# A change to a kernel

A Trainium2 kernel in Tile. Each change is traced through the code before it is run; then its result is given, and at the end why.

## The inputs

From the reference program:

~~~python
kernel_name = 'mk_seq_postln_d1_jaxref_r4_9e87a6'
_drawn_inputs = setup_inputs
def setup_inputs(seed: int=0):
    np.random.seed(seed)
    _w = jnp.asarray
    def _L0_attn_setup():
        import jax, jax.numpy as jnp
        import numpy as np
        B, T, C = (64, 64, 256)
        N_HEAD, HEAD_SIZE, KV_RANK = (16, 64, 128)
        BLOCK_SIZE = 64
        key = jax.random.key(seed)
        ks = jax.random.split(key, 5)
        HD = N_HEAD * HEAD_SIZE
        def init(k, shape):
            fan_in = shape[0]
            bound = 1.0 / np.sqrt(fan_in)
            return jax.random.uniform(k, shape, jnp.float32, -bound, bound)
        return {'x': jax.random.normal(ks[0], (B, T, C), jnp.float32), 'w_kv_down': init(ks[1], (C, KV_RANK)), 'w_kv_up': init(ks[2], (KV_RANK, 2 * HD)), 'w_q': init(ks[3], (C, HD)), 'w_out': init(ks[4], (HD, C))}
    _L0_attn_in = _L0_attn_setup()
    def _L0_ffn_setup():
        import jax, jax.numpy as jnp
        import numpy as np
        DIM = 256
        NUM_EXPERTS = 8
        HIDDEN = 1024
        CAP_FACTOR = 2.0
        B, S = (4, 512)
        key = jax.random.key(seed)
        ks = jax.random.split(key, 6)
        scale_r = 1.0 / np.sqrt(DIM)
        scale_1 = 1.0 / np.sqrt(DIM)
        scale_2 = 1.0 / np.sqrt(HIDDEN)
        return {'x': jax.random.normal(ks[0], (B, S, DIM), dtype=jnp.float32), 'router_w': jax.random.uniform(ks[1], (NUM_EXPERTS, DIM), jnp.float32, -scale_r, scale_r), 'w1': jax.random.uniform(ks[2], (NUM_EXPERTS, DIM, HIDDEN), jnp.float32, -scale_1, scale_1), 'b1': jax.random.uniform(ks[3], (NUM_EXPERTS, HIDDEN), jnp.float32, -scale_1, scale_1), 'w2': jax.random.uniform(ks[4], (NUM_EXPERTS, HIDDEN, DIM), jnp.float32, -scale_2, scale_2), 'b2': jax.random.uniform(ks[5], (NUM_EXPERTS, DIM), jnp.float32, -scale_2, scale_2)}
    _L0_ffn_in = _L0_ffn_setup()
    _d = {'L0_attn_x': _L0_attn_in['x'], 'L0_attn_w_kv_down': _L0_attn_in['w_kv_down'], 'L0_attn_w_kv_up': _L0_attn_in['w_kv_up'], 'L0_attn_w_q': _L0_attn_in['w_q'], 'L0_attn_w_out': _L0_attn_in['w_out'], 'L0_ffn_router_w': _L0_ffn_in['router_w'], 'L0_ffn_w1': _L0_ffn_in['w1'], 'L0_ffn_b1': _L0_ffn_in['b1'], 'L0_ffn_w2': _L0_ffn_in['w2'], 'L0_ffn_b2': _L0_ffn_in['b2']}
    _x0 = _d['L0_attn_x']
    _d['L0_attn_x'] = jax.random.normal(jax.random.fold_in(jax.random.key(seed), 1), (8, 1024, 256), dtype=_x0.dtype)
    del _x0
    return _d
def setup_inputs(seed=0):
    import zlib
    import numpy as np
    out = dict(_drawn_inputs(seed))
    spreads = {}
    factors = {'L0_attn_w_kv_down': 3.317,
     'L0_attn_w_kv_up': 3.225,
     'L0_attn_w_q': 8.0,
     'L0_attn_w_out': 3.342,
     'L0_ffn_b1': 8.0,
     'L0_ffn_b2': 8.0}
    for name, (base, spread) in spreads.items():
        noise = np.random.default_rng([zlib.crc32(name.encode()), seed]).standard_normal(out[name].shape)
        drawn = base * np.exp(spread * noise) if base else spread * noise
        out[name] = jnp.asarray(drawn.astype(out[name].dtype))
    for name, factor in factors.items():
        out[name] = (out[name] * factor).astype(out[name].dtype)
    return out
~~~

## The kernel

This version passes the check below.

~~~python
import math
import numpy as np
import concourse.bacc as bacc
import concourse.bass as bass
import concourse.tile as tile
from concourse import mybir
from concourse.bass import ts
from concourse.bass_isa import ReduceOp
from concourse.bass_utils import run_bass_kernel_spmd
from concourse.masks import make_identity
from concourse._compat import with_exitstack
F32 = mybir.dt.float32
F32R = mybir.dt.float32r
F16 = mybir.dt.float16
BF16 = mybir.dt.bfloat16
I32 = mybir.dt.int32
AF = mybir.ActivationFunctionType
ALU = mybir.AluOpType
AX = mybir.AxisListType
PSUM = bass.MemoryType.PSUM
DRAM = bass.MemoryType.DRAM
P = 128
EPS = 1e-5
TCKW = {}
EB = 5
EB1 = 3
DLY = 7
HI_DVE = ()
HI_POOL = ()
AB = 4
TOK_AT = 2
BB = 4
P16B = (2, 2)
PTB = (2, 3)
ORDER = (0, 4, 1, 5, 2, 6, 3, 7)
class Split:
    def __init__(self, hi, lo):
        self.hi, self.lo = hi, lo
    def __getitem__(self, key):
        return Split(self.hi[key], self.lo[key])
def mm3(nc, out, w, x, first=True, last=True):
    nc.tensor.matmul(out, lhsT=w.hi, rhs=x.hi, start=first, stop=False)
    nc.tensor.matmul(out, lhsT=w.hi, rhs=x.lo, start=False, stop=False)
    nc.tensor.matmul(out, lhsT=w.lo, rhs=x.hi, start=False, stop=last)
@with_exitstack
def attention_phase(ctx, tc, x, w_down, w_up, w_q, w_out, router_w, x1_d, acc_d, cst):
    nc = tc.nc
    NB, T, C = x.shape
    R = w_down.shape[1]
    HD = w_q.shape[1]
    D = 64
    NPAIR = HD // P
    NQ = T // P
    NCK = C // P
    NG = NQ // 2
    E = router_w.shape[0]
    LN_P = 15 * math.log(2.0)
    wp = ctx.enter_context(tc.tile_pool(name="wp", bufs=1))
    sb = ctx.enter_context(tc.tile_pool(name="sb", bufs=2))
    sm = ctx.enter_context(tc.tile_pool(name="sm", bufs=2))
    ps_s = ctx.enter_context(tc.tile_pool(name="ps_s", bufs=2, space=PSUM))
    ps_y = ctx.enter_context(tc.tile_pool(name="ps_y", bufs=1, space=PSUM))
    ps_m = ctx.enter_context(tc.tile_pool(name="ps_m", bufs=2, space=PSUM))
    ident = cst["ident"]
    mask = wp.tile([P, T], BF16, tag="mask", name="mask")
    nc.gpsimd.memset(mask, 0.0)
    nc.gpsimd.affine_select(
        mask[:, T - P :], mask[:, T - P :], pattern=[[-1, P]], compare_op=ALU.is_ge, fill=1e30, base=0, channel_multiplier=1
    )
    wmax = wp.tile([P, 1], F32, tag="wmax", name="wmax")
    def split_weight(name, src, rows, cols, step):
        hi = wp.tile([P, rows, cols], F32R, tag=name + "h", name=name + "h")
        lo = wp.tile([P, rows, cols], F32R, tag=name + "l", name=name + "l")
        for r in range(rows):
            for c in range(0, cols, step):
                t = sb.tile([P, step], F32, tag="e", name=f"{name}_{r}_{c}", bufs=EB)
                nc.sync.dma_start(t, src[ts(r, P), c : c + step])
                nc.vector.tensor_copy(hi[:, r, c : c + step], t)
                nc.vector.tensor_tensor(lo[:, r, c : c + step], t, hi[:, r, c : c + step].bitcast(F32), ALU.subtract)
        return Split(hi, lo)
    wd = split_weight("wd", w_down, NCK, R, R)
    dram = ctx.enter_context(tc.tile_pool(name="wdram", bufs=1, space=DRAM))
    NGR = NPAIR // 2
    wqk_d = [dram.tile([P, 2, 3, P], F32R, tag=f"wqk{p}", name=f"wqk_d{p}") for p in range(NPAIR)]
    wo_d = [dram.tile([P, 2, C], F32R, tag=f"wo{p}", name=f"wo_d{p}") for p in range(NPAIR)]
    wv_d = [dram.tile([P, 2, 256], F32R, tag=f"wv{g}", name=f"wv_d{g}") for g in range(NGR)]
    wmaxs = wp.tile([P, NGR], F32, tag="wmaxs", name="wmaxs")
    def store_split(dst, srcs, name, mx=None):
        n = sum(w for _, w in srcs)
        t = sb.tile([P, n], F32, tag="e", name="ws" + name, bufs=EB)
        o = 0
        for src, w in srcs:
            nc.sync.dma_start(t[:, o : o + w], src)
            o += w
        hl = sb.tile([P, 2, n], F32R, tag="A", name="wh" + name, bufs=AB)
        nc.scalar.copy(hl[:, 0, :], t)
        nc.vector.tensor_tensor(hl[:, 1, :], t, hl[:, 0, :].bitcast(F32), ALU.subtract)
        if mx is not None:
            nc.vector.tensor_reduce(mx, t, AX.X, ALU.max, apply_absolute_value=True)
        nc.gpsimd.dma_start(dst.rearrange("p s n -> p (s n)").bitcast(F32), hl.rearrange("p s n -> p (s n)").bitcast(F32))
    for p in range(NPAIR):
        srcs = [(w_q[ts(c, P), ts(p, P)], P) for c in range(NCK)] + [(w_up[:, ts(p, P)], P)]
        store_split(wqk_d[p].rearrange("p s k n -> p s (k n)"), srcs, f"qk{p}")
        store_split(wo_d[p], [(w_out[ts(p, P), :], C)], f"o{p}")
        if p % 2 == 0:
            g = p // 2
            store_split(wv_d[g], [(w_up[:, HD + g * 256 : HD + (g + 1) * 256], 256)], f"v{g}", wmaxs[:, g : g + 1])
    def fetch(d, tag, shape, name):
        t = sb.tile(shape, F32R, tag=tag, name=name)
        r = "p s k n -> p (s k n)" if len(shape) == 4 else "p s n -> p (s n)"
        nc.scalar.dma_start(t.rearrange(r).bitcast(F32), d.rearrange(r).bitcast(F32))
        return Split(t[:, 0], t[:, 1])
    def fetch_qk(b, p, st):
        st["wqk", p] = fetch(wqk_d[p], "wqk", [P, 2, 3, P], f"wqk{b}_{p}")
    def fetch_o(b, p, st):
        st["wo", p] = fetch(wo_d[p], "wo", [P, 2, C], f"wo{b}_{p}")
    def fetch_v(b, g, st):
        st["wv", g] = fetch(wv_d[g], "wv", [P, 2, 256], f"wv{b}_{g}")
    rwT = wp.tile([P, NCK, E], F32, tag="rwT", name="rwT")
    rw_sb = sb.tile([E, C], F32, tag="e", name="rw_sb", bufs=EB)
    nc.sync.dma_start(rw_sb, router_w)
    for c in range(NCK):
        pt = ps_m.tile([P, 512], F32, tag="m", name=f"rwt{c}")
        nc.tensor.transpose(pt[:, :E], rw_sb[:, ts(c, P)], ident[:E, :E])
        nc.vector.tensor_copy(rwT[:, c, :], pt[:, :E])
    nc.vector.tensor_reduce(wmax, wmaxs, AX.X, ALU.max)
    wmax_all = wp.tile([P, 1], F32, tag="wmax_all", name="wmax_all")
    nc.gpsimd.partition_all_reduce(wmax_all, wmax, channels=P, reduce_op=ReduceOp.max)
    def load_x(b, st):
        st["xT"] = Split(
            sb.tile([P, NCK, T], F32R, tag="xTh", name=f"xTh{b}", bufs=1),
            sb.tile([P, NCK, T], F32R, tag="xTl", name=f"xTl{b}", bufs=1),
        )
        st["lat"] = Split(
            sb.tile([P, T], F32R, tag="lath", name=f"lath{b}", bufs=1),
            sb.tile([P, T], F32R, tag="latl", name=f"latl{b}", bufs=1),
        )
    def unit_x(b, st, n):
        xt = sb.tile([P, 4, C], F32, tag="e", name=f"xt{b}_{n}", bufs=EB)
        nc.scalar.dma_start(xt, x[b, ts(n, 512), :].rearrange("(t p) c -> p t c", p=P))
        for c in range(NCK):
            pt = ps_m.tile([P, 512], F32, tag="m", name=f"xp{b}_{n}_{c}")
            for j in range(4):
                nc.tensor.transpose(pt[:, ts(j, P)], xt[:, j, ts(c, P)], ident)
            hi = st["xT"].hi[:, c, ts(n, 512)]
            nc.scalar.copy(hi, pt)
            nc.vector.tensor_tensor(st["xT"].lo[:, c, ts(n, 512)], pt, hi.bitcast(F32), ALU.subtract)
    def unit_lat(b, st, n):
        pl = ps_m.tile([P, 512], F32, tag="m", name=f"pl{b}_{n}")
        for c in range(NCK):
            mm3(nc, pl, wd[:, c, :], st["xT"][:, c, ts(n, 512)], c == 0, c == NCK - 1)
        hi = st["lat"].hi[:, ts(n, 512)]
        nc.scalar.copy(hi, pl)
        nc.vector.tensor_tensor(st["lat"].lo[:, ts(n, 512)], pl, hi.bitcast(F32), ALU.subtract)
    def scales(b, st):
        lm = sm.tile([P, 1], F32, tag="lm", name=f"lm{b}")
        nc.vector.tensor_reduce(lm, st["lat"].hi.bitcast(F32), AX.X, ALU.max, apply_absolute_value=True)
        lma = sm.tile([P, 1], F32, tag="lma", name=f"lma{b}")
        nc.gpsimd.partition_all_reduce(lma, lm, channels=P, reduce_op=ReduceOp.max)
        bound = sm.tile([P, 1], F32, tag="bound", name=f"bound{b}")
        nc.vector.tensor_scalar(bound, lma, wmax_all, float(R), ALU.mult, ALU.mult)
        nc.vector.tensor_scalar(bound, bound, 2.0**-90, 2.0**90, ALU.max, ALU.min)
        nc.vector.tensor_single_scalar(bound.bitcast(I32), bound.bitcast(I32), 0x7F800000, ALU.bitwise_and)
        vs = sm.tile([P, 1], F32, tag="vs", name=f"vs{b}")
        nc.vector.tensor_scalar(vs.bitcast(I32), bound.bitcast(I32), -1.0, float((254 + 14) << 23), ALU.mult, ALU.add)
        ys = sm.tile([P, 1], F32, tag="ys", name=f"ys{b}")
        nc.vector.tensor_scalar(ys.bitcast(I32), vs.bitcast(I32), -1.0, float(254 << 23), ALU.mult, ALU.add)
        st["vs"], st["ys"] = vs, ys
    def unit_v(b, g, st, t):
        if t == 0:
            st["v", g] = sb.tile([P, NQ, 4, P], F16, tag="v", name=f"v{b}_{g}")
        v = st["v", g]
        pv = ps_m.tile([P, 2, 256], F32, tag="m", name=f"pv{b}_{g}_{t}")
        for j in range(2):
            mm3(nc, pv[:, j, :], st["lat"][:, ts(t + j, P)], st["wv", g])
        src = pv.rearrange("p b (h d) -> p (b h) d", h=4)
        hi = v[:, t : t + 2, :, 0:D].rearrange("p b h d -> p (b h) d")
        lo = v[:, t : t + 2, :, D:P].rearrange("p b h d -> p (b h) d")
        nc.scalar.activation(hi, src, AF.Copy, scale=st["vs"])
        nc.vector.scalar_tensor_tensor(lo, src, st["vs"], hi, ALU.mult, ALU.subtract)
    def own(h):
        return slice(h * D, h * D + D)
    def other(h):
        return slice(D - h * D, 2 * D - h * D)
    def unit_q(b, p, st, n):
        if n == 0:
            st["A", p] = [sb.tile([P, T], F32R, tag="A", name=f"A{b}_{p}_{h}", bufs=AB) for h in range(2)]
        A = st["A", p]
        s = ts(n, 512)
        pq = ps_m.tile([P, 512], F32, tag="m", name=f"pq{b}_{p}_{n}")
        for c in range(NCK):
            mm3(nc, pq, st["wqk", p][:, c, :], st["xT"][:, c, s], c == 0, c == NCK - 1)
        for h in range(2):
            nc.scalar.activation(A[h][own(h), s], pq[own(h), :], AF.Copy, scale=-0.125)
            nc.vector.scalar_tensor_tensor(
                A[h][other(h), s], pq[own(h), :], -0.125, A[h][own(h), s].bitcast(F32), ALU.mult, ALU.subtract
            )
    def unit_k(b, p, st, n):
        if n == 0:
            st["B", p] = [sb.tile([P, T], F32R, tag="B", name=f"B{b}_{p}_{h}", bufs=BB) for h in range(2)]
            st["kl", p] = sb.tile([P, T], F32R, tag="kl", name=f"kl{b}_{p}")
        B, kl = st["B", p], st["kl", p]
        s = ts(n, 512)
        pk = ps_m.tile([P, 512], F32, tag="m", name=f"pk{b}_{p}_{n}")
        mm3(nc, pk, st["wqk", p][:, 2, :], st["lat"][:, s])
        for h in range(2):
            nc.scalar.copy(B[h][own(h), s], pk[own(h), :])
            nc.vector.tensor_tensor(kl[own(h), s], pk[own(h), :], B[h][own(h), s].bitcast(F32), ALU.subtract)
            nc.scalar.dma_start(B[h][other(h), s].bitcast(F32), B[h][own(h), s].bitcast(F32))
    def probs(tag, i, name, bufs):
        big = i >= NQ // 2
        t = sb.tile([P, 4 * P * (NQ if big else NQ // 2)], F16, tag=f"{tag}{big}", name=f"{tag}{name}_{i}", bufs=bufs[big])
        return t[:, : 4 * P * (i + 1)].rearrange("p (h k s c) -> p h k s c", h=2, s=2, c=P)
    def scores(b, p, h, i, st):
        A, B, kl = st["A", p][h], st["B", p][h], st["kl", p]
        big = i >= NQ // 2
        if h == 0:
            st["p16", i] = probs("p16", i, f"{b}_{p}", P16B)
            if i == ORDER[0]:
                st["rs", p] = sm.tile([P, NQ, 2], F32, tag="rs", name=f"rs{b}_{p}")
        p16 = st["p16", i]
        nk = (i + 1) * P
        u = f"{b}_{p}_{h}_{i}"
        S = ps_s.tile([P, T if big else 512], F32, tag="S2" if big else "S1", name=f"S{u}", bufs=2 if big else 1)
        cs = [slice(c, min(c + 512, nk)) for c in range(0, nk, 512)]
        for c in cs:
            nc.tensor.matmul(S[:, c], lhsT=A[:, ts(i, P)], rhs=B[:, c], start=True, stop=False)
        for c in cs:
            nc.tensor.matmul(S[:, c], lhsT=A[own(h), ts(i, P)], rhs=kl[own(h), c], start=False, stop=True)
        m = sm.tile([P, 2], F32, tag="stat", name=f"stat{u}", bufs=6)
        rs = st["rs", p][:, ORDER.index(i), h : h + 1]
        e = sb.tile([P, T if big else 512], F32, tag="e" if big else "e1", name=f"e{u}", bufs=EB if big else EB1)
        nc.vector.tensor_tensor_reduce(
            out=e[:, :nk], in0=S[:, :nk], in1=mask[:, T - nk :], scale=1.0, scalar=3e38, op0=ALU.add, op1=ALU.min, accum_out=m[:, 0:1]
        )
        nc.vector.tensor_scalar(m[:, 1:2], m[:, 0:1], LN_P, None, ALU.add)
        nc.scalar.activation(e[:, :nk], e[:, :nk], AF.Exp, bias=m[:, 1:2], scale=-1.0, accum_out=rs)
        hi, lo = p16[:, h, :, 0, :], p16[:, h, :, 1, :]
        eb = e[:, :nk].rearrange("p (k c) -> p k c", c=P)
        if (i, h) in HI_POOL:
            nc.gpsimd.tensor_scalar(hi, eb, 1.0, 1.0, ALU.mult, ALU.mult)
        elif (i, h) in HI_DVE:
            nc.vector.tensor_copy(hi, eb)
        else:
            nc.scalar.copy(hi, eb)
        nc.gpsimd.tensor_tensor(lo, eb, hi, ALU.subtract)
        if h == 1:
            pT = probs("pT", i, f"{b}_{p}", PTB)
            st["pT", i] = pT
            nc.sync.dma_start_transpose(pT.rearrange("p h k s q -> p (h k s) q"), p16.rearrange("p h k s c -> p (h k s c)"))
    def values(b, p, i, st):
        v = st["v", p // 2]
        pT = st["pT", i]
        n = ORDER.index(i) % 4
        if n == 0:
            st["py"] = ps_y.tile([P, 512], F32, tag="y", name=f"py{b}_{p}_{i}")
        py = st["py"][:, ts(n, P)]
        for kb in range(i + 1):
            for s, d in ((0, 0), (0, D), (1, 0)):
                for h in range(2):
                    nc.tensor.matmul(
                        py[own(h), :],
                        lhsT=v[:, kb, (p % 2) * 2 + h, d : d + D],
                        rhs=pT[:, h, kb, s, :],
                        start=kb == 0 and (s, d) == (0, 0),
                        stop=kb == i and s == 1,
                    )
    def unit_r(b, p, st, f):
        r = sm.tile([P, NQ], F32, tag="r", name=f"r{b}_{p}_{f}")
        nc.vector.reciprocal(r, st["rs", p][:, ts(f, 4), :].rearrange("p s h -> p (s h)"))
        rb = sb.tile([P, 512], F32, tag="rb", name=f"rb{b}_{p}_{f}", bufs=1)
        rb3 = rb.rearrange("p (n d) -> p n d", d=D)
        nc.gpsimd.tensor_scalar(rb3, r.unsqueeze(2).to_broadcast([P, NQ, D]), 1.0, 1.0, ALU.mult, ALU.mult)
        pr = ps_m.tile([P, 512], F32, tag="m", name=f"pr{b}_{p}_{f}")
        for j in range(4):
            nc.tensor.transpose(pr[:, ts(j, P)], rb[:, ts(j, P)], ident)
        R = sb.tile([P, 512], F32, tag="R", name=f"R{b}_{p}_{f}", bufs=1)
        nc.scalar.copy(R, pr)
        st["R", f] = R
    def unit_y(b, p, st, f):
        y = sb.tile([P, 512], F32, tag="Y", name=f"Y{b}_{p}_{f}", bufs=1)
        nc.vector.tensor_tensor(y, st["py"], st["R", f], ALU.mult)
        s = Split(
            sb.tile([P, 512], F32R, tag="yh", name=f"yh{b}_{p}_{f}"),
            sb.tile([P, 512], F32R, tag="yl", name=f"yl{b}_{p}_{f}"),
        )
        nc.gpsimd.tensor_scalar(s.hi, y, 1.0, 1.0, ALU.mult, ALU.mult)
        nc.gpsimd.tensor_tensor(s.lo, y, s.hi.bitcast(F32), ALU.subtract)
        st["y", f] = s
    def unit_out(b, p, st, f, t):
        if p == 0 and f == 0 and t == 0:
            st["acc"] = sb.tile([P, NQ, C], F32, tag="acc", name=f"acc{b}", bufs=1)
            nc.scalar.dma_start(st["acc"], x[b].rearrange("(t p) c -> p t c", p=P))
        y = st["y", f]
        po = ps_m.tile([P, 2, C], F32, tag="m", name=f"po{b}_{p}_{f}_{t}")
        for j in range(2):
            mm3(nc, po[:, j, :], y[:, ts(t + j, P)], st["wo", p])
        i0, i1 = ORDER[f * 4 + t : f * 4 + t + 2]
        acc = st["acc"][:, i0 : i1 + 1 : i1 - i0, :]
        nc.vector.scalar_tensor_tensor(acc, po, st["ys"], acc, ALU.mult, ALU.add)
    def finish(b, st):
        acc = st["acc"]
        layer_norm(nc, sm, acc, f"a{b}")
        nc.sync.dma_start(x1_d[b][1:, 0:C].rearrange("(t p) c -> p t c", p=P), acc)
        nc.scalar.dma_start(acc_d[b][1:, :].rearrange("(t p) c -> p t c", p=P), acc)
        x1T = [sb.tile([P, T], F32, tag="e", name=f"x1T{b}_{c}", bufs=EB) for c in range(NCK)]
        for c in range(NCK):
            for n in range(T // 512):
                pt = ps_m.tile([P, 512], F32, tag="m", name=f"x1p{b}_{c}_{n}")
                for j in range(4):
                    nc.tensor.transpose(pt[:, ts(j, P)], acc[:, 4 * n + j, ts(c, P)], ident)
                nc.scalar.copy(x1T[c][:, ts(n, 512)], pt)
        pl = ps_m.tile([P, NQ, E], F32, tag="m", name=f"logit{b}")
        for t in range(NQ):
            for c in range(NCK):
                nc.tensor.matmul(pl[:, t, :], lhsT=x1T[c][:, ts(t, P)], rhs=rwT[:, c, :], start=c == 0, stop=c == NCK - 1)
        mx = sm.tile([P, NQ], F32, tag="rmx", name=f"rmx{b}")
        nc.vector.tensor_reduce(mx, pl, AX.X, ALU.max)
        g = sm.tile([P, NQ, E], F32, tag="rg", name=f"rg{b}")
        nc.vector.tensor_tensor(g, pl, mx.unsqueeze(2).to_broadcast([P, NQ, E]), ALU.subtract)
        nc.scalar.activation(g, g, AF.Exp)
        nc.vector.tensor_reduce(mx, g, AX.X, ALU.add)
        nc.vector.reciprocal(mx, mx)
        G = cst["G"][:, :, ts(b, E)]
        nc.vector.tensor_tensor(G, g, mx.unsqueeze(2).to_broadcast([P, NQ, E]), ALU.mult)
        nc.sync.dma_start(x1_d[b][1:, C : C + E].rearrange("(t p) c -> p t c", p=P), G)
    states = [dict() for _ in range(NB)]
    todo = {}
    def at(step, f, *a):
        todo.setdefault(step, []).append((f, a))
    NS = 2 * NQ
    for b in range(NB):
        st = states[b]
        base = (b * NPAIR) * NS
        pre = lambda k: -100 + k if b == 0 else base - NS + k
        at(pre(-1), load_x, b, st)
        for n in range(T // 512):
            at(pre(2 * n), unit_x, b, st, n)
            at(pre(4 + n), unit_lat, b, st, n)
        at(pre(7), scales, b, st)
        for p in range(NPAIR):
            s0 = base + p * NS
            pre = lambda k: -100 + k if s0 == 0 else s0 - NS + k
            at(pre(2), fetch_qk, b, p, st)
            for n in range(T // 512):
                at(pre(11 + n), unit_k, b, p, st, n)
                at(pre(13 + n), unit_q, b, p, st, n)
            if p % 2 == 0:
                at(pre(8), fetch_v, b, p // 2, st)
                for t in range(0, NQ, 2):
                    at(s0 + 1 + t // 2, unit_v, b, p // 2, st, t)
            at(s0 + NS - 6, fetch_o, b, p, st)
            for f in range(2):
                s1 = s0 + f * 8 + 8
                at(s1, unit_r, b, p, st, f)
                at(s1 + DLY, unit_y, b, p, st, f)
                for t in range(0, 4, 2):
                    at(s1 + DLY + 1 + t // 2, unit_out, b, p, st, f, t)
        at(base + NPAIR * NS + DLY + 6, finish, b, st)
    total = NB * NPAIR * NS
    for s in range(min(todo), max(todo) + 1):
        if 0 <= s < total:
            b, r = divmod(s, NPAIR * NS)
            p, r = divmod(r, NS)
            scores(b, p, r % 2, ORDER[r // 2], states[b])
        d = s - DLY
        if 0 <= d < total and d % 2 == 1:
            b, r = divmod(d, NPAIR * NS)
            p, r = divmod(r, NS)
            values(b, p, ORDER[r // 2], states[b])
        for f, a in todo.get(s, []):
            f(*a)
def layer_norm(nc, sm, x, name):
    n = x.shape[1]
    mv = sm.tile([P, n, 2], F32, tag="lnmv", name="lnmv" + name)
    for t in range(n):
        st = sm.tile([P, 6], F32, tag="lnst", name=f"lnst{name}_{t}")
        nc.vector.bn_stats(st, x[:, t, :])
        nc.vector.bn_aggr(mv[:, t, :], st)
    v = sm.tile([P, n], F32, tag="lnv", name="lnv" + name)
    nc.vector.tensor_scalar(v, mv[:, :, 1], EPS, None, ALU.add)
    r = sm.tile([P, n], F32, tag="lnr", name="lnr" + name)
    nc.vector.tensor_single_scalar(r.bitcast(I32), v.bitcast(I32), 1, ALU.logical_shift_right)
    nc.vector.tensor_scalar(r.bitcast(I32), r.bitcast(I32), -1.0, float(0x5F3759DF), ALU.mult, ALU.add)
    t = sm.tile([P, n], F32, tag="lnt", name="lnt" + name)
    for _ in range(4):
        nc.vector.tensor_tensor(t, r, r, ALU.mult)
        nc.vector.tensor_tensor(t, t, v, ALU.mult)
        nc.vector.tensor_scalar(t, t, -0.5, 1.5, ALU.mult, ALU.add)
        nc.vector.tensor_tensor(r, r, t, ALU.mult)
    for k in range(n):
        nc.vector.tensor_scalar(x[:, k, :], x[:, k, :], mv[:, k, 0:1], r[:, k : k + 1], ALU.subtract, ALU.mult)
@with_exitstack
def route_phase(ctx, tc, cst, NB, E, capacity):
    nc = tc.nc
    G, pos, X = cst["G"], cst["pos"], cst["X"]
    NQ = G.shape[1]
    BE = NB * E
    wk = ctx.enter_context(tc.tile_pool(name="wk", bufs=1))
    ps = ctx.enter_context(tc.tile_pool(name="ps_r", bufs=1, space=PSUM))
    ones = wk.tile([P, P], F16, tag="ones", name="ones")
    nc.gpsimd.memset(ones, 1.0)
    tri = wk.tile([P, P], F16, tag="tri", name="tri")
    nc.gpsimd.memset(tri, 1.0)
    nc.gpsimd.affine_select(tri, tri, pattern=[[1, P]], compare_op=ALU.is_gt, fill=0.0, base=0, channel_multiplier=-1)
    row = wk.tile([P, NQ], F32, tag="row", name="row")
    nc.gpsimd.iota(row, pattern=[[P, NQ]], base=1, channel_multiplier=1, allow_small_or_imprecise_dtypes=True)
    def over(a, n):
        return a.unsqueeze(1).to_broadcast([P, NQ, n])
    def count(ge, n, name):
        c = ps.tile([P, n], F32, tag="cnt" + name, name="cnt" + name)
        for t in range(NQ):
            nc.tensor.matmul(c, lhsT=ones, rhs=ge[:, t, :], start=t == 0, stop=t == NQ - 1)
        return c
    HALF = BE // 2
    halves = [slice(k * HALF, (k + 1) * HALF) for k in range(2)]
    thr = wk.tile([P, BE], F32, tag="thr", name="thr")
    nc.vector.memset(thr, 0.0)
    cand = wk.tile([P, BE], F32, tag="cand", name="cand")
    ok = wk.tile([P, BE], I32, tag="ok", name="ok")
    ge = wk.tile([P, NQ, BE], F16, tag="ge", name="ge")
    for bit in range(29, -1, -1):
        for k, s in enumerate(halves):
            nc.vector.tensor_single_scalar(cand[:, s].bitcast(I32), thr[:, s].bitcast(I32), 1 << bit, ALU.bitwise_or)
            nc.vector.tensor_tensor(ge[:, :, s], G[:, :, s], over(cand[:, s], HALF), ALU.is_ge)
            c = count(ge[:, :, s], HALF, str(k))
            nc.vector.tensor_single_scalar(ok[:, s], c, float(capacity), ALU.is_ge)
            nc.vector.copy_predicated(thr[:, s], ok[:, s], cand[:, s])
    def prefix(z, name):
        r = ps.tile([P, NQ, BE], F32, tag="pre", name=name, bufs=2)
        nc.tensor.matmul(r, lhsT=tri, rhs=z[:, 1:, :], start=True, stop=False)
        for j in range(2, NQ):
            nc.tensor.matmul(r[:, j:, :], lhsT=ones, rhs=z[:, 1 : NQ + 1 - j, :], start=False, stop=False)
        nc.tensor.matmul(r, lhsT=ones, rhs=z[:, :NQ, :], start=False, stop=True)
        return r
    gt, eq = ge, wk.tile([P, NQ + 1, BE], F16, tag="eq", name="eq")
    nc.vector.memset(eq[:, 0, :], 0.0)
    nc.vector.tensor_tensor(gt, G, over(thr, BE), ALU.is_gt)
    c = count(gt, BE, "g")
    need = wk.tile([P, BE], F32, tag="need", name="need")
    nc.vector.tensor_scalar(need, c, -1.0, float(capacity), ALU.mult, ALU.add)
    nc.vector.tensor_tensor(eq[:, 1:, :], G, over(thr, BE), ALU.is_equal)
    rank = prefix(eq, "rank")
    few = wk.tile([P, NQ, BE], F16, tag="few", name="few")
    nc.vector.tensor_tensor(few, rank, over(need, BE), ALU.is_lt)
    nc.vector.tensor_tensor(few, few, eq[:, 1:, :], ALU.mult)
    sel = wk.tile([P, NQ + 1, BE], F16, tag="sel", name="sel")
    nc.vector.memset(sel[:, 0, :], 0.0)
    nc.vector.tensor_tensor(sel[:, 1:, :], few, gt, ALU.add)
    slot = prefix(sel, "slot")
    far = float(64 * P)
    q = wk.tile([P, NQ, BE], F32, tag="q", name="q")
    nc.vector.scalar_tensor_tensor(q, sel[:, 1:, :], -far, slot, ALU.mult, ALU.add)
    nc.vector.tensor_scalar(q, q, far, None, ALU.add)
    rowb = row.unsqueeze(2).to_broadcast([P, NQ, BE])
    g1 = wk.tile([P, NQ, BE], F32, tag="g1", name="g1")
    g2 = wk.tile([P, NQ, BE], F32, tag="g2", name="g2")
    nc.vector.tensor_scalar(g1, q, float(P), None, ALU.is_ge)
    nc.vector.tensor_scalar(g2, q, float(2 * P), None, ALU.is_ge)
    nc.vector.scalar_tensor_tensor(q, g1, -float(P), q, ALU.mult, ALU.add)
    nc.vector.scalar_tensor_tensor(pos, g2, -float(P), q, ALU.mult, ALU.add)
    nc.vector.tensor_tensor(X[:, :, :, 2], g2, rowb, ALU.mult)
    nc.vector.tensor_tensor(g2, g1, g2, ALU.subtract)
    nc.vector.tensor_tensor(X[:, :, :, 1], g2, rowb, ALU.mult)
    nc.vector.tensor_scalar(g1, g1, -1.0, 1.0, ALU.mult, ALU.add)
    nc.vector.tensor_tensor(X[:, :, :, 0], g1, rowb, ALU.mult)
@with_exitstack
def expert_phase(ctx, tc, w1, b1, w2, b2, x1_d, acc_d, out, cst, capacity):
    nc = tc.nc
    NB, T, C = out.shape
    E, _, H = w1.shape
    NQ, NCK, NK = T // P, C // P, H // P
    ROW = C + E
    GROUPS = [(o, min(P, capacity + 1 - o)) for o in range(0, capacity + 1, P)]
    N = capacity + 1
    ident = cst["ident"]
    wk = ctx.enter_context(tc.tile_pool(name="fw", bufs=2))
    fs = ctx.enter_context(tc.tile_pool(name="fs", bufs=2))
    sm = ctx.enter_context(tc.tile_pool(name="fsm", bufs=2))
    ps = ctx.enter_context(tc.tile_pool(name="ps_f", bufs=2, space=PSUM))
    iota = wk.tile([P, P], F16, tag="iota", name="iota", bufs=1)
    nc.gpsimd.iota(iota, pattern=[[1, P]], base=0, channel_multiplier=0, allow_small_or_imprecise_dtypes=True)
    def columns(src, n, name):
        rows = src.shape[0] * n
        t = wk.tile([rows, P], F32, tag=name + "r", name=name + "r", bufs=1)
        nc.sync.dma_start(t, src.rearrange("e (k p) -> (e k) p", p=P))
        pt = ps.tile([P, 512], F32, tag="y", name=name + "p", bufs=1)
        nc.tensor.transpose(pt[:, :rows], t, ident[:rows, :rows])
        c = wk.tile([P, rows], F32, tag=name, name=name, bufs=1)
        nc.vector.tensor_copy(c, pt[:, :rows])
        return c
    b1c, b2c = columns(b1, NK, "b1"), columns(b2, NCK, "b2")
    def weights(e):
        w1s = Split(*(wk.tile([P, NCK, H], F32R, tag="w1" + s, name=f"w1{s}{e}") for s in "hl"))
        w2s = Split(*(wk.tile([P, NK, C], F32R, tag="w2" + s, name=f"w2{s}{e}") for s in "hl"))
        steps = []
        def step(w, src, s):
            t = wk.tile([P, 1024], F32, tag="ws", name=f"ws{e}_{len(steps)}")
            hi, lo = w.hi.rearrange("p a b -> p (a b)")[:, s], w.lo.rearrange("p a b -> p (a b)")[:, s]
            nc.sync.dma_start(t if src.shape[0] == P else t.rearrange("p (k c) -> p k c", c=C), src if src.shape[0] == P else src.rearrange("(k p) c -> p k c", p=P))
            nc.scalar.copy(hi, t)
            nc.vector.tensor_tensor(lo, t, hi.bitcast(F32), ALU.subtract)
        for c in range(NCK):
            steps.append((step, (w1s, w1[e, ts(c, P), :], ts(c, H))))
        n = 1024 // C
        for k in range(0, NK, n):
            steps.append((step, (w2s, w2[e, k * P : (k + n) * P, :], slice(k * C, (k + n) * C))))
        return w1s, w2s, steps
    def indices(e, b, st):
        oh = fs.tile([P, NQ, P], F16, tag="oh", name=f"oh{e}_{b}")
        k = b * E + e
        pi = ps.tile([P, len(GROUPS)], F32, tag="i", name=f"pi{e}_{b}", bufs=1)
        for t in range(NQ):
            nc.vector.tensor_scalar(oh[:, t, :], iota, cst["pos"][:, t, k : k + 1], None, ALU.is_equal)
        for t in range(NQ):
            nc.tensor.matmul(pi, lhsT=oh[:, t, :], rhs=cst["X"][:, t, k, :], start=t == 0, stop=t == NQ - 1)
        idx = sm.tile([P, len(GROUPS)], I32, tag="idx", name=f"idx{e}_{b}", bufs=TOK_AT + 6)
        nc.vector.tensor_copy(idx, pi)
        st["idx"] = idx
    def gather(e, b, st):
        tok = fs.tile([P, len(GROUPS), ROW], F32, tag="tok", name=f"tok{e}_{b}", bufs=TOK_AT + 2)
        for g, (o, n) in enumerate(GROUPS):
            nc.gpsimd.indirect_dma_start(
                out=tok[:n, g, :],
                out_offset=None,
                in_=x1_d[b],
                in_offset=bass.IndirectOffsetOnAxis(ap=st["idx"][:n, g : g + 1], axis=0),
            )
        st["tok"] = tok
    def tokens(e, b, st):
        tok = st["tok"]
        tT = Split(*(fs.tile([P, NCK, N], F32R, tag="tT" + s, name=f"tT{s}{e}_{b}") for s in "hl"))
        for c in range(NCK):
            pt = ps.tile([P, N], F32, tag="t", name=f"pt{e}_{b}_{c}", bufs=1)
            for g, (o, n) in enumerate(GROUPS):
                nc.tensor.transpose(pt[:, o : o + n], tok[:n, g, ts(c, P)], ident[:n, :n])
            nc.scalar.copy(tT.hi[:, c, :], pt)
            nc.vector.tensor_tensor(tT.lo[:, c, :], pt, tT.hi[:, c, :].bitcast(F32), ALU.subtract)
        st["tT"] = tT
    def hidden(e, b, st, w1s):
        h = Split(*(fs.tile([P, NK, N], F32R, tag="h" + s, name=f"h{s}{e}_{b}") for s in "hl"))
        for k in range(NK):
            ph = ps.tile([P, N], F32, tag="h", name=f"ph{e}_{b}_{k}", bufs=2)
            for c in range(NCK):
                mm3(nc, ph, w1s[:, c, ts(k, P)], st["tT"][:, c, :], c == 0, c == NCK - 1)
            a = fs.tile([P, N], F32, tag="g", name=f"g{e}_{b}_{k}", bufs=3)
            nc.scalar.activation(a, ph, AF.Gelu, bias=b1c[:, e * NK + k : e * NK + k + 1], scale=1.0)
            nc.vector.tensor_copy(h.hi[:, k, :], a)
            nc.vector.tensor_tensor(h.lo[:, k, :], a, h.hi[:, k, :].bitcast(F32), ALU.subtract)
        st["h"] = h
    def outputs(e, b, st, w2s):
        h, tok, idx = st["h"], st["tok"], st["idx"]
        oT = fs.tile([P, NCK, N], F32, tag="oT", name=f"oT{e}_{b}")
        for c in range(NCK):
            po = ps.tile([P, N], F32, tag="o", name=f"po{e}_{b}_{c}", bufs=2)
            for k in range(NK):
                mm3(nc, po, w2s[:, k, ts(c, P)], h[:, k, :], k == 0, k == NK - 1)
            nc.scalar.activation(oT[:, c, :], po, AF.Identity, bias=b2c[:, e * NCK + c : e * NCK + c + 1], scale=1.0)
        yo = fs.tile([P, len(GROUPS), C], F32, tag="yo", name=f"yo{e}_{b}", bufs=4)
        for g, (o, n) in enumerate(GROUPS):
            py = ps.tile([P, 512], F32, tag="y", name=f"py{e}_{b}_{g}", bufs=1)
            for c in range(NCK):
                nc.tensor.transpose(py[:n, ts(c, P)], oT[:, c, o : o + n], ident)
            nc.vector.tensor_scalar(yo[:n, g, :], py[:n, :C], tok[:n, g, C + e : C + e + 1], None, ALU.mult)
        st["yo"] = yo
    def scatter(e, b, st, g):
        n = GROUPS[g][1]
        nc.gpsimd.indirect_dma_start(
            out=acc_d[b],
            out_offset=bass.IndirectOffsetOnAxis(ap=st["idx"][:n, g : g + 1], axis=0),
            in_=st["yo"][:n, g, :],
            in_offset=None,
            compute_op=ALU.add,
        )
    def finish(b):
        a = fs.tile([P, NQ, C], F32, tag="fin", name=f"fin{b}")
        nc.sync.dma_start(a, acc_d[b][1:, :].rearrange("(t p) c -> p t c", p=P))
        layer_norm(nc, sm, a, f"f{b}")
        nc.sync.dma_start(out[b].rearrange("(t p) c -> p t c", p=P), a)
    units = [(e, b) for e in range(E) for b in range(NB)]
    states = [dict() for _ in units]
    ws = {0: weights(0)}
    for f, a in ws[0][2]:
        f(*a)
    NGR = len(GROUPS)
    for k in range(len(units) + TOK_AT + 2 + NGR):
        if k < len(units):
            indices(*units[k], states[k])
            gather(*units[k], states[k])
        u = k - TOK_AT
        if 0 <= u < len(units):
            tokens(*units[u], states[u])
        u -= 1
        if 0 <= u < len(units):
            e, b = units[u]
            hidden(e, b, states[u], ws[e][0])
            if e + 1 < E:
                if b == 0:
                    ws[e + 1] = weights(e + 1)
                steps = ws[e + 1][2]
                n = len(steps)
                for f, a in steps[b * n // NB : (b + 1) * n // NB]:
                    f(*a)
        u -= 1
        if 0 <= u < len(units):
            e, b = units[u]
            outputs(e, b, states[u], ws[e][1])
        for g in range(NGR - 1, -1, -1):
            if 0 <= u - g < len(units):
                e, b = units[u - g]
                scatter(e, b, states[u - g], g)
                if e == E - 1 and g == NGR - 1:
                    finish(b)
@with_exitstack
def body(ctx, tc, x, w_down, w_up, w_q, w_out, router_w, w1, b1, w2, b2, out):
    nc = tc.nc
    NB, T, C = x.shape
    E = router_w.shape[0]
    capacity = T * 2 // E + 1
    cp = ctx.enter_context(tc.tile_pool(name="cst", bufs=1))
    dram = ctx.enter_context(tc.tile_pool(name="rows", bufs=1, space=DRAM))
    x1_d = [dram.tile([T + 1, C + E], F32, tag=f"x1{b}", name=f"x1_d{b}") for b in range(NB)]
    acc_d = [dram.tile([T + 1, C], F32, tag=f"acc{b}", name=f"acc_d{b}") for b in range(NB)]
    cst = {"ident": cp.tile([P, P], F32, tag="ident", name="ident")}
    make_identity(nc, cst["ident"])
    cst["G"] = cp.tile([P, T // P, NB * E], F32, tag="G", name="G")
    with tc.tile_pool(name="zero", bufs=1) as zp:
        zero = zp.tile([1, C + E], F32, tag="zero", name="zero")
        nc.vector.memset(zero, 0.0)
        for b in range(NB):
            nc.sync.dma_start(x1_d[b][0:1, :], zero)
            nc.scalar.dma_start(acc_d[b][0:1, :], zero[:, :C])
    attention_phase(tc, x, w_down, w_up, w_q, w_out, router_w, x1_d, acc_d, cst)
    with tc.tile_pool(name="slots", bufs=1) as sp:
        cst["pos"] = sp.tile([P, T // P, NB * E], F32, tag="pos", name="pos")
        cst["X"] = sp.tile([P, T // P, NB * E, 3], F16, tag="X", name="X")
        route_phase(tc, cst, NB, E, capacity)
        expert_phase(tc, w1, b1, w2, b2, x1_d, acc_d, out, cst, capacity)
_INS = [
    "L0_attn_x",
    "L0_attn_w_kv_down",
    "L0_attn_w_kv_up",
    "L0_attn_w_q",
    "L0_attn_w_out",
    "L0_ffn_router_w",
    "L0_ffn_w1",
    "L0_ffn_b1",
    "L0_ffn_w2",
    "L0_ffn_b2",
]
def kernel(**inputs):
    nc = bacc.Bacc("TRN2", target_bir_lowering=False, num_devices=1)
    arrays, args = {}, []
    for name in _INS:
        a = np.ascontiguousarray(inputs[name])
        arrays[f"in_{name}_dram"] = a
        args.append(nc.dram_tensor(f"in_{name}_dram", a.shape, mybir.dt.from_np(a.dtype), kind="ExternalInput").ap())
    args.append(nc.dram_tensor("out_0_dram", inputs[_INS[0]].shape, F32, kind="ExternalOutput").ap())
    with tile.TileContext(nc, **TCKW) as tc:
        body(tc, *args)
    r = run_bass_kernel_spmd(nc, [arrays], core_ids=[0])
    return r.results[0]["out_0_dram"]
~~~

## The check

Each version is built for the chip and then run in the instruction-level simulator with its race detector on. The run must end, and the outputs must be finite and agree with the reference within bounds. A version can fail by a data race, a semaphore race, a deadlock, NaN or inf, wrong values, a read of memory that it has not written, or a refusal by the build. The simulator fills memory that was never written with NaN and refuses most reads of bytes that still belong to an earlier tile. Tile gives a tile its slot at its first write; tiles of one tag take their slots in the order in which the code first writes them, while other ready work may be reordered; a deadlock over slots is found when the kernel is built.

## Change 1, to the kernel above

~~~diff
--- before.py
+++ after.py
@@ -28,6 +28,9 @@
 HI_DVE = ()
 HI_POOL = ()
 AB = 4
+FQ = -4
+KAT = (11, 12)
+QAT = (13, 14)
 TOK_AT = 2
 BB = 4
 P16B = (2, 2)
@@ -340,11 +343,11 @@
         at(pre(7), scales, b, st)
         for p in range(NPAIR):
             s0 = base + p * NS
-            pre = lambda k: -100 + k if s0 == 0 else s0 - NS + k
-            at(pre(2), fetch_qk, b, p, st)
+            pre = lambda k: -90 + k if s0 == 0 else s0 - NS + k
+            at(pre(FQ), fetch_qk, b, p, st)
             for n in range(T // 512):
-                at(pre(11 + n), unit_k, b, p, st, n)
-                at(pre(13 + n), unit_q, b, p, st, n)
+                at(pre(KAT[n]), unit_k, b, p, st, n)
+                at(pre(QAT[n]), unit_q, b, p, st, n)
             if p % 2 == 0:
                 at(pre(8), fetch_v, b, p // 2, st)
                 for t in range(0, NQ, 2):
~~~

### Trace

1. Diff, in order.
 - Hunk 1 adds the constants `FQ = -4`, `KAT = (11, 12)`, `QAT = (13, 14)`. No buffer is touched.
 - Hunk 2a changes the prologue base for `s0 == 0` from -100 to -90. It moves `fetch_qk`, `unit_k`, `unit_q` and `fetch_v` of batch 0, pair 0.
 - Hunk 2b moves `fetch_qk` from `pre(2)` to `pre(FQ)`: tag "wqk", default 2 buffers, written by the scalar DMA queue.
 - Hunk 2c replaces `11 + n` and `13 + n` by table lookups: tags "A", "B", "kl", "m".

2. Lookups. `T // 512` = 1024/512 = 2, so n is 0 and 1. `KAT[n]` gives 11, 12 and `QAT[n]` gives 13, 14, equal to the old values. No index leaves the tuples, and for every `s0 > 0` `unit_k` and `unit_q` stay at the same steps.

3. Does the lambda pick up the wrong base? `pre` is redefined inside the pair loop, after the outer `pre(7)` for `scales` has been called; the next batch redefines it before use. `at` evaluates it at once, so no late binding occurs.

4. Prologue, batch 0. `load_x` is at -101, `unit_x` at -100 and -98, `unit_lat` at -96 and -95, `scales` at -93. Pair 0 now has `fetch_qk` at -94, `fetch_v` at -82, `unit_k` at -79 and -78, `unit_q` at -77 and -76. Does any consumer precede its producer? `unit_k` reads `st["wqk", 0]` (set at -94) and `st["lat"]` (filled by -95); `unit_q` reads xT (filled by -98). `unit_v` at steps 1 to 4 reads the wv fetched at -82. The first `scores` is at step 0, after -76. The loop begins at `min(todo)` = -101, so every entry is visited.

5. Source bytes of the early fetch. `wqk_d[p]` is written by `store_split` in a loop over all 8 pairs (NPAIR = 1024/128), traced before any step. The fetch reads the same DRAM tile, and Tile adds the wait for that write. Pair 1's fetch at 16 - 20 = -4 also falls after those stores.

6. Slots of "wqk". Each tile is 2·3·128·4 = 3072 bytes per partition, two slots. For pair p with `s0 > 0`, the fetch is at s0-20, with reads at s0-5, s0-4 (`unit_k`) and s0-3, s0-2 (`unit_q`). Is a third tile ever live?
 - First trips: pair 0 takes slot 0 at -94 and is last read at -76. Pair 1 takes slot 1 at -4, read at 11 to 14. Pair 2 (s0 = 32) is fetched at 12 into slot 0, free since -76, while pair 1 is still read at 13 and 14.
 - Middle: pair 5 (s0 = 80) is fetched at 60 into pair 3's slot, whose last read was 48-2 = 46. Pair 4 is live until 62 in the other slot.
 - Two tiles overlap, never three.

7. Batch border. Batch 1 has base 128. Its pair 0 is fetched at 108, before `load_x` at 111. `fetch_qk` needs only `wqk_d` and stores into `states[1]`, a dict that already exists. The slot belonged to batch 0 pair 6 (s0 = 96), last read at 94. Pair 7 (s0 = 112), fetched at 92, is read until 110 in the other slot. Last trip: batch 7 pair 7 (s0 = 1008) is fetched at 988; pair 5's last read was at 974. No further fetch follows.

8. Could the earlier fetch stall the scalar queue into a cycle? The fetch waits only for the matmuls of pair p-2, traced 14 steps earlier, and those depend on nothing traced after the fetch. At step s0-4, `unit_k(p, 1)` is appended before the next pair's fetch, so its `nc.scalar.dma_start` into B comes first in the trace. A fetch of the next pair does not wait for the current pair's reads. No ring forms.

9. Data ordering of the DMA. The Trainium skill (DMA: Bandwidth & Descriptors) warns that one queue orders no two DMAs and that only the full completion count means the data has landed. Tile attaches that wait to the tile's readers, which are TensorE matmuls on `t[:, 0]` and `t[:, 1]`. A longer gap between fetch and read leaves the dependency in place.

10. Other tags. In the prologue the relative order of the traced units remains x, lat, `scales`, `fetch_v`, k, q; only `fetch_qk` moves, to between lat and `scales`. It uses no PSUM and shares its tag with nothing else. Thus the "A", "B", "m" and "e" first-write orders are unchanged, and no tile grows.

11. Weighing. No fault is found. The riskiest access is the fetch at s0-20, issued while the previous pair's weights are still read until s0-18; the two slots close it, because the reused slot's last read is at s0-34. Numerical operations are identical. The forecast is a pass.

Verdict before the run: it passes the check (chance of passing: 95 in 100).

### Result

The version passed the check.

## Why change 1 passed

A near version read memory that it had not written, or went out of bounds:

~~~text
RuntimeError: Attempt to read data for sbuf tensor lath1_4160 (id: 558) accessed memory that's potentially conflicting with
  - lath0_315 (line 138, id: 61)
~~~

From that version to this one:

~~~diff
--- before.py
+++ after.py
@@ -30,6 +30,6 @@
 AB = 4
 FQ = -4
-KAT = (3, 5)
-QAT = (7, 9)
+KAT = (11, 12)
+QAT = (13, 14)
 TOK_AT = 2
 BB = 4
~~~

The easiest place to break is a batch border. `unit_k` reads `st["lat"]`, whose tags "lath" and "latl" have `bufs=1`; with any number of buffers it must be traced after `unit_lat` has written that batch's tile.

For batch 1, `base` is 128. `at(pre(4 + n), unit_lat, b, st, n)` puts the writes at steps 116 and 117. `KAT = (11, 12)` puts `unit_k` of its pair 0 at 123 and 124, with 7 steps of margin for each n. `unit_q` at 125 and 126 likewise follows `unit_x` at 112 and 114.

The near version's `KAT = (3, 5)` puts `unit_k` n = 0 at step 115, before the `unit_lat` at 116. The single slot then still belongs to batch 0's tile, which fits the message naming `lath1_4160` against `lath0_315`. Batch 0 escaped there: with `-90 + k` its `unit_k` ran at -87 and -85, after `unit_lat` at -96 and -95. The near `QAT = (7, 9)` gives 119 and 121, still after `unit_x`, so `KAT` is the differing line that explains the message.

The rule comes from the code's trace order and from the check's refusal to read bytes that still belong to an earlier tile, which the message shows.

The trace in hindsight. The forecast was right. Step 2 decided it: `KAT[n]` and `QAT[n]` equal the old offsets, so for `s0 > 0` the reads of "lat" and xT stay where they were. Step 4 counted producer before consumer for batch 0 only; the batch 1 border, 116 and 117 against 123 and 124, was not worked out, and step 11 named the "wqk" slots as the riskiest access.

Step 8 is false in "waits only for the matmuls of pair p-2, traced 14 steps earlier": the fetch also waits for the `store_split` write that step 5 names, and batch 0's pair 2 fetches at 12 after a last read at -76, 88 steps; batch 0's pairs 0 and 1 have no p-2. For these three pairs step 11's last read "at s0-34" does not hold either, and in step 8 "At step s0-4" misses batch 0's pair 0, whose `unit_k` n = 1 runs at -78. The pass settles the doubts about slot order and cycles for the simulator; no chip run is shown.

To carry over. When a step table of a software pipeline is retimed, compute at the second batch's border the step of each read of a `bufs=1` tile against the step of its write, since the prologue's different base can hide an inversion in the first batch.
